# A change to a kernel

A Trainium2 kernel in raw Bass. Each change is traced through the code before it is run; then its result is given, and at the end why.

## The inputs

From the reference program:

~~~python
kernel_name = 'mk_gnn_resnorm_d2_gnn_r8_93a449'
~~~

The reference program's inputs, by name, type and shape:

~~~text
x: float32 [12500, 64]
src: int32 [400000]
dst: int32 [400000]
edge_attr_16: float32 [400000, 16]
L0_gnn_W0: float32 [64, 64]
L0_gnn_b0: float32 [64]
L0_gnn_W1: float32 [64, 64]
L0_gnn_b1: float32 [64]
L0_gnn_W2: float32 [64, 64]
L0_gnn_b2: float32 [64]
L1_gnn_W_edge: float32 [64, 16]
L1_gnn_b_edge: float32 [64]
L1_gnn_W1: float32 [64, 64]
L1_gnn_b1: float32 [64]
L1_gnn_gamma: float32 [64]
L1_gnn_beta: float32 [64]
L1_gnn_W2: float32 [64, 64]
L1_gnn_b2: float32 [64]
~~~

## The kernel

This version passes the check below. Parts that the changes do not touch are left out, as marked.

~~~python
import math
from collections import namedtuple
from contextlib import ExitStack
import concourse.bass as bass
from concourse import mybir
F32 = mybir.dt.float32
BF16 = mybir.dt.bfloat16
F16 = mybir.dt.float16
F8 = mybir.dt.float8e4
I32 = mybir.dt.int32
U16 = mybir.dt.uint16
ALU = mybir.AluOpType
ACT = mybir.ActivationFunctionType
AX = mybir.AxisListType
P = 128
NODES, EDGES, D, EDIM = 12500, 400000, 64, 16
LAYERS = 3
BLOCKS = -(-NODES // P)
FULL_BLOCKS = NODES // P
REST = NODES - FULL_BLOCKS * P
WIN = 512
WB = WIN // P
WINDOWS = -(-BLOCKS // WB)
PADDED = WINDOWS * WB
TILES = EDGES // P
UNIT = 5
GRAN = 2 * UNIT
# ... lines 28 to 33 stand in the diff
BIG = 1.0e6
HALF = WIN // 2
OCTET = 8
QUAD = 4
QCOLS = QUAD * BLOCKS
PIECES = 7
PB = BLOCKS // PIECES
UNIT_COUNT = 16.0
LO_SCALE = 2048.0
RUN = 16
RUNS = EDGES // RUN
PAD_ROW = RUNS
RUNS_PER_ITEM = P // RUN
SPREAD = 5.0
STAGES = 4
TURN_AT = 40
FIND_AT = 104
ITEM_COST = {4: (31, 16), 2: (19, 8), 1: (14, 6)}
NODE_COST = 4
Item = namedtuple("Item", "half octet at width d0 k")
Octet = namedtuple("Octet", "half index quads begin end")
# ... lines 55 to 69 left out
ORDER = list(range(HALVES - 1, -1, -1))
ITEMS = [item for half in ORDER for item in plan_half(half)]
CHUNKS = -(-len(ITEMS) // P)
SLOTS = CHUNKS * P
# ... lines 74 to 104 left out
D0_SPLIT, K_SPLIT = 50 * P, 35 * P
def plan_runs():
# ... lines 107 to 113 left out
    for begin, number, width, d0, k, half in groups:
        cut = D0_SPLIT - begin
        if 0 < cut < number:
            runs += [[begin, 1, 1, cut, width, d0, 0], [D0_SPLIT, 1, 1, number - cut, width, d0, cut]]
        elif (runs and runs[-1][3:5] == [number, width] and runs[-1][5] + runs[-1][2] * width == d0 and runs[-1][6] == 0
                and begin != D0_SPLIT and d0 % HALF):
# ... lines 120 to 123 left out
    for run in runs:
        last = merged[-1] if merged else None
        if last and run[2] * run[4] == HALF and last[2:5] == run[2:5] and last[5] - last[1] * HALF == run[5] and run[0] != D0_SPLIT:
# ... lines 127 to 131 left out
SETS = [(0, 1), (1, 2)] + [(c, min(c + 15, CHUNKS)) for c in range(2, CHUNKS, 15)]
NEAR = SETS[-1][0]
FIRST_SET = {a: n for n, (a, b) in enumerate(SETS)}
SET_OF = [n for n, (a, b) in enumerate(SETS) for c in range(a, b)]
TURN_BEFORE = {c * P + TURN_AT: c + 1 for c in range(CHUNKS - 1)}
FIND_BEFORE = {max(0, (a - 2)) // 4 * P + FIND_AT: n for n, (a, b) in enumerate(SETS) if n >= 2}
# ... lines 138 to 181 left out
BUCKETS = SORTED * BLOCKS + 1
RANK_EVERY = 4
RANKS = BLOCKS // RANK_EVERY
STREAMS = 4
HOTS = 9
AHEAD = 5
RANK_NODES, RANK_LATE = 7, 17
# ... lines 189 to 223 left out
CHUNK_TILES = 8
# ... lines 225 to 239 left out
    after = next((d for d in range(least, NODES) if edges_before(d)[0] - edges_before(d)[1] >= end), NODES)
# ... lines 241 to 267 left out
def gnn_kernel(nc, x, src, dst, dst_rows, edge_runs, edge_recs, attr, w_l0, b_l0, w_edge, b_edge, w1, b1, gamma, beta,
               w2, b2, out):
    ctx = ExitStack()
    with ctx:
# ... lines 272 to 275 left out
        def sem(name):
            return ctx.enter_context(nc.semaphore(name))
# ... lines 278 to 280 left out
        extremes = nc.dram_tensor("extremes", (2, FOLD * (TILES // FOLD)), F32, kind="Internal").ap()
        degrees = nc.dram_tensor("degrees", (STRIPS, PADDED, P), F32, kind="Internal").ap()
        counts = nc.dram_tensor("counts", (WINDOWS, 2, P, BLOCKS * HALF // 4), I32, kind="Internal").ap()
        src_key = sb("src_key", [P, GRANULES * GRAN], I32)
# ... lines 285 to 287 left out
        tmp = sb("tmp", [P, PADDED, D])
# ... lines 289 to 294 left out
        keys_i = wide[:, 0:KEYS].bitcast(I32)
        digit_i = wide[:, KEYS:2 * KEYS].bitcast(I32)
        src_lo = hid_row[:, KEYS:2 * KEYS]
        src_hi = tmp_row[:, 0:KEYS]
        win_words = [wide[:, h * (BLOCKS * HALF // 4):(h + 1) * (BLOCKS * HALF // 4)].bitcast(I32) for h in range(2)]
        win_counts = [w.bitcast(F8).rearrange("p (b d) -> p b d", d=HALF) for w in win_words]
        piece_words = wide[:, 0:BLOCKS * WIN // 4].bitcast(I32).rearrange("p (k h n) -> p k h n", k=PIECES, h=2)
# ... lines 302 to 311 left out
        lo_cols = hid_row[:, 0:SLOTS // 2].bitcast(F16)
# ... lines 313 to 325 left out
        stat = sb("stat", [P, 4, PADDED])
# ... lines 327 to 329 left out
        ident = sb("ident", [P, P])
        idx = sb("idx", [P, 2, UNIT], I32)
# ... lines 332 to 345 left out
        FC = TILES // FOLD
        feat_row = feat[:, :, :].rearrange("p b f -> p (b f)")
        fold = feat_row[0:FOLD, 0:FC * P].bitcast(I32)
        near_i = feat_row[:, 0:NEAR * P].bitcast(I32).rearrange("p (c e) -> p c e", e=P)
        near = feat_row[:, 0:NEAR * P].rearrange("p (c e) -> p c e", e=P)
        ext = agg_a[0:FOLD, 0:3 * (FC + 1)].rearrange("p (n c) -> p n c", n=3)
        d0_row, d0_rest = tmp_row[0:FOLD, 0:D0_SPLIT], src_key[0:FOLD, 0:SLOTS - D0_SPLIT].bitcast(F32)
        k_row, k_rest = hid_row[0:1, 0:K_SPLIT], dst_key[0:1, 0:SLOTS - K_SPLIT]
        under = hid_row[:, SLOTS // 2 + 2 * P * 8:SLOTS // 2 + 2 * P * 8 + 15 * FC].rearrange("p (c e) -> p c e", e=FC)
        def d0_cells(a, b):
            return d0_row[:, a:b] if b <= D0_SPLIT else d0_rest[:, a - D0_SPLIT:b - D0_SPLIT]
        def k_cells(a, b):
            return k_row[:, a:b] if b <= K_SPLIT else k_rest[:, a - K_SPLIT:b - K_SPLIT]
# ... lines 359 to 363 left out
        rows_b = hid_row[:, 0:BLOCKS * P // 2].bitcast(F16).rearrange("p (b f) -> p b f", f=P)
        layer_rows = [rows_f16, rows_b, rows_f16]
        x1_two = rows_b
        pow_row = sb("pow_row", [1, P + 4])
        onehot_h = onehot[:, :, :, :].rearrange("p s k n -> p (s k n)").bitcast(F16)
        onehot_f = onehot[:, :, :, :].rearrange("p s k n -> p (s k n)").bitcast(F32)
        in_rows = onehot_f[0:BLOCKS, 0:STRIPS * P].rearrange("b (s p) -> b s p", s=STRIPS)
        def onehot_cols(at, n):
            return onehot_f[:, at:at + n]
        work = onehot_cols(STRIPS * P, 2 * WB * D).rearrange("p (s b f) -> p s b f", s=2, b=WB)
        stage = onehot_cols(0, STAGES * 2 * P).bitcast(I32).rearrange("p (s r n) -> p s r n", s=STAGES, n=2 * RUN)
        TEMP = STAGES * 2 * P
        lo_i, hi_i = (onehot_cols(TEMP + n * 2 * P, 2 * P).bitcast(I32).rearrange("p (s r n) -> p s r n", s=2, n=RUN) for n in range(2))
        lo_f, key_f = (onehot_cols(TEMP + (2 + n) * 2 * P, 2 * P).rearrange("p (s r n) -> p s r n", s=2, n=RUN) for n in range(2))
        lo_f2, key_f2 = (onehot_cols(TEMP + (2 + n) * 2 * P, 2 * P).rearrange("p (s e) -> p s e", s=2) for n in range(2))
        FREE = TEMP + 8 * P
        ident16 = onehot_cols(FREE, P // 2).bitcast(F16)
        d0_col, k_col, tile_col, near_col, first_col = (onehot_cols(FREE + P // 2 + n * CHUNKS, CHUNKS) for n in range(5))
        tile_i, near_ci = (onehot_cols(FREE + P // 2 + n * CHUNKS, CHUNKS).bitcast(I32) for n in (5, 6))
        shift = spare[0:FOLD, 0:2 * FOLD].bitcast(F32)
        run_idx = spare[:, RUN_AT:RUN_AT + 2 * RUNS_PER_ITEM * CHUNKS].bitcast(I32).rearrange("p (c j) -> p c j", j=RUNS_PER_ITEM)
# ... lines 385 to 390 stand in the diff
        w_d = sb("w_d", [P, LAYERS, D])
        flag = sb("flag", [1, 1], I32)
        norm_l = sb("norm_l", [P, PADDED])
        g_ext = rows16[0:WINDOWS, :, :, :].rearrange("p s k n -> p (s k n)").bitcast(F32)[:, 0:4 * GRANULES].rearrange("p (n g) -> p n g", n=4)
        iota_g = agg_b[0:WINDOWS, 0:GRANULES]
        lims = agg_a[0:WINDOWS, 100:106]
        tri = agg_a[0:WINDOWS, 110:110 + WINDOWS + 1]
        bounds = sb("bounds", [1, WINDOWS, 4], I32)
        lo_hot = onehot[:, :, :, 0:P]
        rows16_f = rows16[:, :, :, :].rearrange("p s k n -> p (s k n)").bitcast(F32)
        keys_a, keys_b = rows16_f[:, 0:KEYS_A], hid_row[:, BLOCKS * P // 2:BLOCKS * P // 2 + RANKED - KEYS_A]
        key_i = feat_row[:, 0:RANKED].bitcast(I32)
        key_hi, key_sum = feat_row[:, RANKED:2 * RANKED], feat_row[:, 2 * RANKED:3 * RANKED]
        def keys_of(a, b):
            return keys_a[:, a:b] if b <= KEYS_A else keys_b[:, a - KEYS_A:b - KEYS_A]
        hots = HOTS - 2
        bucket_hot = [onehot_cols(TEMP + n * BLOCKS, BLOCKS).bitcast(F16) for n in range(hots)]
        bucket_hot += [wide[:, BLOCKS * P + n * BLOCKS:BLOCKS * P + (n + 1) * BLOCKS].bitcast(F16) for n in range(HOTS - hots)]
        ranked = onehot_cols(TEMP + hots * BLOCKS, 2 * BLOCKS).bitcast(F16).rearrange("p (s c) -> p s c", s=2)
        taken = [onehot_cols(at, GRAN * RECORD).rearrange("p (t r) -> p t r", r=RECORD) for at in (TEMP + (hots + 2) * BLOCKS, FREE + P // 2 + 2 * P)]
        before_of, after_of = (onehot_cols(FREE + P // 2 + n * P, P).bitcast(F16).rearrange("p (s e) -> p s e", s=2) for n in range(2))
        base_row = hid_row[0:1, SLOTS // 2:SLOTS // 2 + 2 * BUCKETS].rearrange("o (s c) -> o s c", s=2)
# ... lines 413 to 431 left out
        g_attr = rows16_f[0:UNIT * EDIM, 0:ATTR_RING * P].rearrange("p (s e) -> p s e", s=ATTR_RING)
        c_attr = rows16_f[:, ATTR_RING * P:(ATTR_RING + 2) * P].rearrange("p (s e) -> p s e", s=2)
        AT = (ATTR_RING + 2) * P
        c_lo_i = rows16_f[:, AT:AT + 2 * CHUNK_TILES].bitcast(I32).rearrange("p (s k) -> p s k", s=2)
        c_dst = rows16_f[:, AT + 2 * CHUNK_TILES:AT + 4 * CHUNK_TILES].rearrange("p (s k) -> p s k", s=2)
        c_lo = rows16_f[:, AT + 4 * CHUNK_TILES:AT + 5 * CHUNK_TILES].bitcast(F16).rearrange("p (s k) -> p s k", s=2)
        c_flat = rows16_f[:, 1024:1024 + 2 * CHUNK_TILES * EDIM].rearrange("p (s r) -> p s r", s=2)
        ident16_e = rows16_f[:, AT + 6 * CHUNK_TILES:AT + 6 * CHUNK_TILES + P // 2].bitcast(F16)
        tmp16 = tmp_row.bitcast(F16)
        c_hot = tmp16[:, 0:2 * CHUNK_TILES * WIN].rearrange("p (s k n) -> p s k n", s=2, k=CHUNK_TILES)
        g_hot = onehot_h[:, 0:HOT_RING * UNIT * UNIT_NODES].rearrange("p (s k n) -> p s k n", s=HOT_RING, k=UNIT)
        g_base = tmp_row[:, CHUNK_TILES * WIN:CHUNK_TILES * WIN + len(BASES)]
        base_check = hid_row[0:1, BLOCKS * P // 2 + 28:BLOCKS * P // 2 + 28 + len(BASES)]
        banks = pb("banks", [P, 8, WIN])
        acc_a, acc_b, node_ps, edge0_ps, edge1_ps, small_ps, deg_ps, in_ps = (banks[:, n, :] for n in range(8))
        edge_ps = [edge0_ps, edge1_ps]
        octet_ps = [banks[:, 2 * n:2 * n + 2, :] for n in range(2)]
        out_ps, in_sum_ps = banks[:, 4, 0:QCOLS], banks[:, 7, 0:HALF]
        turn_ps = banks[:, 6, :].rearrange("p (s n e) -> p s n e", s=2, n=2)
        d0_ps, k_ps = ([banks[:, 2 * n + m, 0:CHUNKS] for m in range(2)] for n in range(2))
        search_ps = [small_ps, in_ps]
        acc_d = [banks[:, 0, :], banks[:, 1, :]]
        agg_d = [agg_a, agg_b]
        rank_ps = [banks[:, n, 0:BUCKETS] for n in (3, 4, 6, 7)]
        g_acc, c_acc, g_ps = [banks[:, 0, :], banks[:, 1, :]], banks[:, 2, :], banks[:, 3, 0:UNIT * D]
        c_ps, lo_ps = [banks[:, 4, :], banks[:, 5, :]], banks[:, 6, :]
        turned_ps, hidden_ps = banks[:, 7, 0:P], banks[0:D, 7, :]
# ... lines 459 to 464 stand in the diff
        s_zero = sem("s_zero")
        s_iota = sem("s_iota")
        s_rows_d0 = sem("s_rows_d0")
        s_rows_k = sem("s_rows_k")
        s_d0 = sem("s_d0")
        s_k = sem("s_k")
        s_fmax = sem("s_fmax")
        s_back = sem("s_back")
        s_rank = sem("s_rank")
        s_search = sem("s_search")
        s_tile = sem("s_tile")
        s_near = [sem(f"s_near{n}") for n in range(len(SETS))]
        s_find = sem("s_find")
        s_stage = [sem(f"s_stage{n}") for n in range(STAGES)]
        s_unpack = sem("s_unpack")
        s_turned = sem("s_turned")
        s_cols = sem("s_cols")
        s_ext = sem("s_ext")
        s_extb = sem("s_extb")
        s_extw = sem("s_extw")
# ... lines 485 to 540 left out
        s_dexp_in = sem("s_dexp_in")
        s_dexp = sem("s_dexp")
        class EdgeSems:
            def __init__(self, n):
                self.idx = [sem(f"s_idx{n}_{s}") for s in range(2)]
                self.rows = [[sem(f"s_rows{n}_{s}_{i}") for s in range(2)] for i in range(LAYERS if n == 0 else 1)]
                self.read = n < LAYERS and [sem(f"s_read{n}_{s}") for s in range(2)]
                self.attr = n == LAYERS and [sem(f"s_attr{n}_{s}") for s in range(2)]
                self.hot = [sem(f"s_onehot{n}_{s}") for s in range(2)]
                self.sum = [sem(f"s_sum{n}_{s}") for s in range(2)]
                self.ea = n == LAYERS and [sem(f"s_ea{n}_{s}") for s in range(2)]
                self.msg = n == LAYERS and [sem(f"s_msg{n}_{s}") for s in range(2)]
                self.p1 = n == LAYERS and [sem(f"s_p1{n}_{s}") for s in range(2)]
                self.r1 = n == LAYERS and [sem(f"s_r1{n}_{s}") for s in range(2)]
                self.p2 = n == LAYERS and [sem(f"s_p2{n}_{s}") for s in range(2)]
                self.p3 = n == LAYERS and [sem(f"s_p3{n}_{s}") for s in range(2)]
                self.win = sem(f"s_win{n}")
                self.agg = sem(f"s_agg{n}")
                self.node = sem(f"s_node{n}")
                self.nodec = sem(f"s_nodec{n}")
                self.fwin = n == LAYERS and sem(f"s_fwin{n}")
# ... lines 562 to 568 stand in the diff
        s_step, STEP0 = s_used, len(MARKS)
        PIECE_MARK, RANK_MARK, NODE_MARK = plan_marks()
        s_rowf, ROWF0 = s_unpack, CHUNKS
        s_rowi, ROWI0 = s_find, len(SETS)
        s_put, PUT0 = s_near[2:4], [16 * (b - a) for a, b in SETS[2:4]]
        PUT_END = [PUT0[s] + 16 * GRAN * len(range(s, RANKED // GRAN, 2)) for s in range(2)]
        s_take, TAKE0 = [s_load, s_w], [32, 16 * (6 * LAYERS + 2 + CHUNK_TILES + 6)]
        s_base, BASE0 = s_iota, 2
        s_x1two, X1TWO0 = s_fmax, 1
        s_tail, TAIL0 = s_rows_d0, 2
        s_grow = [*gathered_sems.rows[0], *gathered_sems.rows[1], *gathered_sems.rows[2]]
        s_gattr = [*gin_sems.attr, *gin_sems.idx]
        s_rec = [*gathered_sems.idx, *gathered_sems.read]
        s_gea, s_gmsg = gin_sems.ea
        s_ghi, s_glo = gin_sems.p1
        s_ghot, s_gused = gin_sems.hot
        s_prep, s_lo = gin_sems.r1
        s_src, s_far = gin_sems.p2
        s_turnc, s_cattr = gin_sems.p3
        s_cmsg, s_chi = gathered_sems.hot
        s_clo, s_chot = gathered_sems.sum
        s_cused, s_ended = gin_sems.sum
        s_xagg, s_xnode, s_xnodec = gathered_sems.agg, gathered_sems.node, gathered_sems.nodec
        s_flat, s_link, s_bases = s_hist[0], s_gdeg, s_deg
        block = ctx.enter_context(nc.Block())
        FIRST_AT, END_AT, AHEAD_AT, WORK_AT = 22, 48, 74, 100
        def limits(engine, w):
            first = engine.value_load(bounds[0:1, bass.ds(w, 1), 0], min_val=0, max_val=WINDOWS * GRANULES)
            end = engine.value_load(bounds[0:1, bass.ds(w, 1), 1], min_val=1, max_val=WINDOWS * GRANULES)
            return first, end
        def steps_ahead(engine, w):
            return engine.value_load(bounds[0:1, bass.ds(w, 1), 2], min_val=0, max_val=WINDOWS * GRANULES)
        def steps_before(engine, n):
            if n in (0, GIN):
                return 0
            return engine.value_load(bounds[0:1, WINDOWS - 1, 1:2], min_val=1, max_val=WINDOWS * GRANULES) * n
        def windows_before(n):
            return 0 if n == GIN else n * WINDOWS
        def granule(engine, j, ahead):
            return nc.s_assert_within(engine.snap(j - ahead), 0, GRANULES - 1, skip_runtime_bounds_check_because="bounds are clamped")
        def slot(n):
# ... lines 610 to 619 stand in the diff
                    sp.dma_start(w_a[part * D:(part + 1) * D, n, 0:D], w_l0[n]).then_inc(s_w, 16)
                    sp.dma_start(w_d[part * D:(part + 1) * D, n, :], w_l0[n]).then_inc(s_w, 16)
                sp.dma_start(w_b[0:D, n, 0:D], w_l0[n]).then_inc(s_w, 16)
                sp.dma_start(bias[:, n, :], b_l0[n].to_broadcast([P, D])).then_inc(s_w, 16)
            for part in range(2):
                sp.dma_start(w1_a[part * D:(part + 1) * D, :], w1).then_inc(s_w, 16)
            for k in range(CHUNK_TILES):
                sp.dma_start(w_edge_blk[k * EDIM:(k + 1) * EDIM, k, :], w_edge).then_inc(s_w, 16)
            sp.dma_start(w2_sb[0:D, :], w2).then_inc(s_w, 16)
            sp.dma_start(bias[:, LAYERS, :], b_edge.to_broadcast([P, D])).then_inc(s_w, 16)
            sp.dma_start(w2_sb[D:D + 1, :], b2).then_inc(s_w, 16)
            for n, v in enumerate((b1, gamma, beta)):
                sp.dma_start(cols[:, n:n + 1], v).then_inc(s_w, 16)
            sp.wait_ge(s_ext, 1)
            for n in range(2):
                sp.dma_start(extremes[n:n + 1, :].rearrange("o (p t) -> p (o t)", p=FOLD), ext[:, n, 0:FC]).then_inc(s_extb, 16)
            sp.wait_ge(s_zero, 2)
            sp.dma_start(counts[WINDOWS - 1, 1, :, :], win_words[1]).then_inc(s_store[1], 16)
            sp.wait_ge(s_search, len(SETS))
            sp.wait_ge(s_k, 2)
            sp.dma_start(src_key[:, 0:TILES], src).then_inc(s_load, 16)
            sp.dma_start(dst_key[:, 0:TILES].bitcast(I32), dst).then_inc(s_load, 16)
            def store_in_row(n):
                sp.wait_ge(s_inrow, n + 1)
                sp.dma_start(degrees[:, 2 * ORDER[n]:2 * ORDER[n] + 2, :].rearrange("s b p -> s (b p)"),
                             in_row[0:P:STRIP, :]).then_inc(s_instore, 16)
# ... lines 646 to 660 left out
            def fill(n):
                words = sorted_recs[0:BUCKET_ROW[SORTED], :].rearrange("(p r) w -> p (r w)", p=P)
                a, b = n * KEYS_A, min((n + 1) * KEYS_A, BUCKET_ROW[SORTED] * RECORD // P)
                sp.dma_start(words[:, a:b], rows16_f[:, 0:b - a]).then_inc(s_fill, 16)
            done = 0
            for n, half in enumerate(ORDER):
                if n == 2:
                    sp.wait_ge(s_zero, 3)
# ... lines 669 to 672 left out
                if n == EXTREMES_TURN:
                    sp.wait_ge(s_extb, 32)
                    sp.wait_ge(s_find, len(SETS))
# ... lines 676 to 689 left out
                sp.dma_start(counts[half // 2, half % 2, :, :], win_words[half % 2]).then_inc(s_store[half % 2], 16)
# ... lines 691 to 787 left out
        def _(pool):
# ... lines 789 to 796 left out
            def item_rows(runs, which):
                for begin, halves, groups, number, width, d0, k in runs:
                    end = begin + halves * groups * number
                    if which == 0:
                        levels = [[-HALF, halves], [width, groups], [0, number]]
                        last = G.iota(d0_cells(begin, end), [l for l in levels if l[1] > 1] or levels[2:], base=d0, channel_multiplier=0, **exact)
                    elif number > 1 or k:
                        last = G.iota(k_cells(begin, end), [[0, halves * groups], [RUNS_PER_ITEM, number]], base=k * RUNS_PER_ITEM, channel_multiplier=0, **exact)
# ... lines 805 to 807 left out
            item_rows(early, 0).then_inc(s_rows_d0, 1)
            G.memset(shift[:, :], 0.0).then_inc(s_tri, 1)
            G.memset(ident[:, :], 0.0).then_inc(s_tri, 1)
            pool.wait_ge(s_tri, 2)
            G.affine_select(out=shift[:, :], in_=shift[:, :], pattern=[[-1, FOLD]], compare_op=ALU.not_equal,
                            fill=1.0, base=1, channel_multiplier=1).then_inc(s_tri, 1)
            G.affine_select(out=ident[:, :], in_=ident[:, :], pattern=[[-1, P]], compare_op=ALU.not_equal,
                            fill=1.0, base=0, channel_multiplier=1).then_inc(s_tri, 1)
            item_rows(late, 0)
            G.memset(d0_cells(len(ITEMS), SLOTS), 2.0 * NODES).then_inc(s_rows_d0, 1)
# ... lines 818 to 824 left out
            item_rows(late, 1).then_inc(s_rows_k, 1)
            G.iota(iota_key, [[1, QCOLS]], base=0, channel_multiplier=0, **exact)
            G.iota(iota_lots, [[1, P], [0, LOTS]], base=0, channel_multiplier=0, **exact).then_inc(s_rows_k, 1)
# ... lines 828 to 831 left out
            def near_rows(n):
                pool.wait_ge(s_tile, n + 1)
                if n == len(SETS) - 1:
                    pool.wait_ge(s_find, SET_OF[CHUNKS - NEAR - 1] + 1)
                for c in range(*SETS[n]):
                    G.indirect_dma_start(out=near_i[:, c % NEAR, :], out_offset=None, in_=dst_rows[:, :],
# ... lines 838 to 853 left out
            for n in range(2, len(SETS)):
# ... lines 855 to 857 left out
            for c in range(2 * len(SETS) - 2, CHUNKS):
                item_edges(c)
            def rank_tables():
                pool.wait_ge(s_turned, CHUNKS)
# ... lines 862 to 871 left out
                for w, tiles in enumerate([*BUCKET_TILES, LATER_TILES]):
                    cells = slice(w * BLOCKS, min((w + 1) * BLOCKS, BUCKETS))
                    G.iota(base_row[:, 0, cells], [[tiles * P, cells.stop - cells.start]], base=BUCKET_ROW[w], channel_multiplier=0, **exact)
                    last = G.memset(base_row[:, 1, cells], tiles * P / 2)
                last.then_inc(s_base, 1)
            def put_records():
                for g in range(RANKED // GRAN):
                    pool.wait_ge(s_take[g % 2], TAKE0[g % 2] + 16 * (g // 2 + 1))
                    for n in range(2):
                        pool.wait_ge(s_rowi, ROWI0 + g * 2 + n + 1)
                        for k in range(UNIT):
                            t = (g * 2 + n) * UNIT + k
                            G.indirect_dma_start(out=sorted_recs[:, :], out_offset=bass.IndirectOffsetOnAxis(ap=keys_of(t, t + 1).bitcast(I32), axis=0),
# ... lines 885 to 929 left out
        def _(dve):
            chain = [s_chain, 0]
            def link(ins):
                chain[1] += 1
                ins.then_inc(chain[0], 1)
                dve.wait_ge(chain[0], chain[1])
            V = nc.vector
            V.memset(w_a[:, :, :], 0.0)
            V.memset(w_edge_blk[:, :, :], 0.0)
            V.memset(bounds[:, :, :], 0)
            V.memset(src_key[:, TILES:], 0)
            V.memset(zeros16[:, :], 0.0)
            V.memset(k_row, 0.0)
            V.memset(k_rest, 0.0)
            link(V.memset(w_b[:, :, :], 0.0))
            V.memset(w_b[D:D + 1, :, D:D + 1], 1.0).then_inc(s_memset, 1)
            dve.wait_ge(s_memset, 1)
            V.memset(ones_f[:, :], 1.0)
            V.memset(ones16[:, :], 1.0)
            V.memset(ones_col[:, :], 1.0)
            V.memset(ones_h[:, :], 1.0).then_inc(s_ident, 1)
# ... lines 951 to 962 stand in the diff
            V.tensor_reduce(ext[:, 1, 0:FC], fold3, axis=AX.X, op=ALU.min).then_inc(s_ext, 1)
            dve.wait_ge(s_back, 1)
            before_col = scale[0:FOLD, 6:7]
            V.tensor_copy(before_col, small_ps[0:FOLD, FC:FC + 1])
            link(V.tensor_tensor(steps[:, 0:FC], ext[:, 0, 0:FC], small_ps[0:FOLD, 0:FC], ALU.subtract))
            def rank(a, b):
                V.tensor_scalar(d0_cells(a, b), d0_cells(a, b), before_col, None, ALU.is_ge).then_inc(s_rank, 1)
            def over_cells(col, a, b, n):
                return col[:, a:b].rearrange("p (c o) -> p c o", o=1).to_broadcast([P, b - a, n])
            def find_tile(n):
                a, b = SETS[n]
                dve.wait_ge(s_search, n + 1)
                found = search_ps[n % 2][:, 0:(b - a) * (FC + 1)].rearrange("p (c t) -> p c t", t=FC + 1)
                link(V.tensor_tensor(under[:, 0:b - a, :], found[:, :, 0:FC], over_cells(d0_col, a, b, FC), ALU.is_lt))
                link(V.tensor_reduce(tile_col[:, a:b], under[:, 0:b - a, :], axis=AX.X, op=ALU.add))
                link(V.tensor_tensor(tile_col[:, a:b], tile_col[:, a:b], found[:, :, FC], ALU.add))
                link(V.tensor_scalar(tile_col[:, a:b], tile_col[:, a:b], float(TILES - 1), None, ALU.min))
                V.tensor_copy(tile_i[:, a:b], tile_col[:, a:b]).then_inc(s_tile, 1)
                V.scalar_tensor_tensor(out=first_col[:, a:b], in0=tile_col[:, a:b], scalar=float(RUNS_PER_ITEM), in1=k_col[:, a:b],
                                       op0=ALU.mult, op1=ALU.add)
            def find_runs(n):
                a, b = SETS[n]
# ... lines 985 to 999 left out
                if c >= 2:
                    dve.wait_ge(s_turned, c - 1)
                edges_src, edges_dst = stage[:, c % STAGES, :, 0:RUN], stage[:, c % STAGES, :, RUN:2 * RUN]
                V.tensor_scalar(lo_i[:, s], edges_src, P - 1, None, ALU.bitwise_and)
                V.tensor_scalar(hi_i[:, s], edges_src, P.bit_length() - 1, None, ALU.logical_shift_right)
                link(V.tensor_scalar(key_f[:, s], edges_dst, d0_col[:, c:c + 1], float(BLOCKS), ALU.subtract, ALU.mult))
                V.tensor_copy(lo_f[:, s], lo_i[:, s])
                V.tensor_tensor(key_f[:, s], key_f[:, s], hi_i[:, s], ALU.add).then_inc(s_unpack, 1)
            dve.wait_ge(s_rows_d0, 1)
            dve.wait_ge(s_d0, 1)
            V.tensor_copy(d0_col[:, 0:2], d0_ps[0][:, 0:2])
            rank(0, 2 * P)
            dve.wait_ge(s_k, 1)
            link(V.tensor_copy(k_col[:, 0:2], k_ps[0][:, 0:2]))
            dve.wait_ge(s_iota, 2)
            find_tile(0)
            find_tile(1)
            dve.wait_ge(s_d0, 2)
            V.tensor_copy(d0_col[:, 2:CHUNKS], d0_ps[1][:, 2:CHUNKS])
            rank(2 * P, D0_SPLIT)
# ... lines 1020 to 1033 stand in the diff
                link(V.tensor_scalar(keys_i, src_key[:, :], P.bit_length() - 1, None, ALU.logical_shift_right))
                link(V.tensor_copy(src_hi, keys_i))
            def number(n):
                return pow_row[:, n:n + 1]
            X_MAX, W_MAX, S_MAX, BOUND, POWER, SCALE, UNSCALE, B_MAX = 0, 1, 4, 5, 6, 7, 8, 9
            E_BOUND, E_ATTR, E_WEIGHT, E_BIAS, UNCOUNTED, OUTSIDE, FULL, LARGE, FAR, ANY = 12, 13, 14, 15, 16, 17, 18, 20, 21, 12
            def edge_bounds():
                dve.wait_ge(s_load, 32)
                V.memset(dst_key[:, TILES:], -1.0)
                V.tensor_copy(dst_key[:, 0:TILES], dst_key[:, 0:TILES].bitcast(I32))
                V.tensor_scalar(win_base[:, :], iota_win[:, 0:WINDOWS], float(WIN), None, ALU.mult)
                V.memset(e_max[:, TILES:], -1.0)
                link(V.memset(e_min[:, TILES:], BIG))
                link(V.tensor_scalar(lims[:, 1:2], lims[:, 0:1], float(WIN), None, ALU.add))
                dve.wait_ge(s_extw, 32)
                dve.wait_ge(s_fill, FILL0 + 16 * FILLS)
                V.tensor_reduce(g_ext[:, 0, :], e_max.rearrange("p (g t) -> p g t", t=GRAN), axis=AX.X, op=ALU.max)
                link(V.tensor_reduce(g_ext[:, 1, :], e_min.rearrange("p (g t) -> p g t", t=GRAN), axis=AX.X, op=ALU.min))
                dve.wait_ge(s_tri, 7)
                greatest, least = (g_ext[0:1, n, GRANULES - len(BASES):] for n in range(2))
                over, under = (g_ext[0:1, 2 + n, 0:len(BASES)] for n in range(2))
# ... lines 1055 to 1103 left out
            def power(bound):
                link(V.tensor_scalar(number(BOUND), bound, 2.0 ** -100, None, ALU.max))
                link(V.tensor_scalar(number(POWER).bitcast(I32), number(BOUND).bitcast(I32), 0x7F800000, None, ALU.bitwise_and))
# ... lines 1107 to 1115 left out
            for n in range(len(ITEMS)):
# ... lines 1117 to 1131 left out
                if n in LOT_FROM:
# ... lines 1133 to 1139 left out
                    if item.width != SINGLE:
                        cells = item.width * BLOCKS
                        of = slice(n % KEY_RING, n % KEY_RING + size)
                        V.tensor_tensor(key_ring[:, s, 0:size * cells].rearrange("p (n j e) -> p n j e", n=size, e=2),
                                        iota_key[:, 0:cells].rearrange("p (o j e) -> p o j e", o=1, e=2).to_broadcast([P, size, cells // 2, 2]),
                                        key_cols[:, of, :].rearrange("p n (o e) -> p n o e", o=1).to_broadcast([P, size, cells // 2, 2]),
# ... lines 1146 to 1177 left out
            def split(n):
# ... lines 1179 to 1182 left out
            def layer_norm(signal, back, count):
# ... lines 1184 to 1188 left out
                V.tensor_scalar(stat[:, 2, 0:BLOCKS], stat[:, 1, 0:BLOCKS], 1.0 / D, LN_EPS, ALU.mult, ALU.add).then_inc(signal, 1)
# ... lines 1190 to 1209 left out
            def rank_to(slots):
                while done[0] < min(slots, RANKED):
                    t = done[0]
                    a, b = rank_columns(t)
                    if t == 0:
                        dve.wait_ge(s_turned, CHUNKS)
# ... lines 1216 to 1223 left out
                    if t % UNIT == UNIT - 1:
                        dve.wait_ge(s_rowf, ROWF0 + t + 1)
                        unit = keys_of(t + 1 - UNIT, t + 1)
                        V.tensor_scalar(unit.bitcast(I32), unit, float(SORTED_ROWS - 1), 0.0, ALU.min, ALU.max).then_inc(s_rowi, 1)
# ... lines 1228 to 1237 left out
            def next_scale(n):
                turn = (n * WINDOWS) * RANKS
                rank_to(turn + RANK_NODES)
# ... lines 1241 to 1250 left out
                rank_to(turn + RANK_LATE)
# ... lines 1252 to 1254 left out
            def finish_window(m):
# ... lines 1256 to 1261 left out
                turn = m * RANKS + (RANK_LATE if i == 0 and n < LAYERS - 1 else RANK_NODES)
                rank_to(turn)
# ... lines 1264 to 1268 left out
                rank_to(turn + 1)
                link(V.tensor_scalar(h, h, 0.0, -1.0, ALU.max, ALU.add))
                rank_to(turn + 3)
                dve.wait_ge(s_dexp, m + 1)
                link(V.tensor_tensor(t, t, h, ALU.add))
                if n < LAYERS - 1:
                    link(V.tensor_tensor(t, t, across(norm_o, b), ALU.mult))
                    rank_to(turn + 4)
                    rows = layer_rows[n + 1]
                    split_rows(rows, b).then_inc(s_drows, 1)
                    rank_to(turn + 5)
# ... lines 1280 to 1285 left out
                rank_to(turn + 4)
# ... lines 1287 to 1289 left out
                rank_to(turn + 5)
# ... lines 1291 to 1293 left out
                rank_to(turn + 8)
# ... lines 1295 to 1300 left out
                rank_to(turn + 9)
# ... lines 1302 to 1344 left out
            def gathered_layer(n):
                if n == 0:
# ... lines 1347 to 1361 left out
                    split(0)
# ... lines 1363 to 1374 left out
                if n < LAYERS - 1:
# ... lines 1376 to 1378 left out
                    split(n + 1)
# ... lines 1380 to 1383 left out
            def sorted_edge_sums():
                def prepare(j):
# ... lines 1386 to 1388 left out
                    ints = recs[:, j % REC_RING, 0:tiles, :].bitcast(I32)
# ... lines 1390 to 1435 left out
                V.tensor_copy(ident16_e, ident[:, :])
# ... lines 1437 to 1517 left out
        def _(act):
# ... lines 1519 to 1553 left out
                if c >= SINGLES // P:
                    at = c * P % KEY_RING
                    last = A.copy(key_cols[:, at:at + P, :], turn_ps[:, c % 2, 1, :].rearrange("p (n o) -> p n o", o=1).to_broadcast([P, P, 2]))
                last.then_inc(s_cols, 1)
            def in_degrees(n):
                act.wait_ge(s_insum, n + 1)
                if n:
                    act.wait_ge(s_instore, 16 * n)
                A.copy(in_row, in_sum_ps).then_inc(s_inrow, 1)
            scan_words = attr.rearrange("u k p -> (u k p)").rearrange("(p c) -> p c", p=P)
            def load_scan(k):
                act.dma_start(scan[k % 2], scan_words[:, k * SCAN:(k + 1) * SCAN]).then_inc(s_scan[k % 2], 16)
            def scan_attributes(h):
                k = h - 1
                if h == 0:
                    act.wait_ge(s_bounds, 1)
                    load_scan(0)
                    load_scan(1)
                    return
                if k >= 1 and k + 1 < SCANS:
                    act.wait_ge(s_scanned, SCANNED0 + k)
# ... lines 1575 to 1580 stand in the diff
                hook, other = divmod(n - SCAN_FROM, SCAN_EVERY)
                if 0 <= hook <= SCANS and other == 0:
                    scan_attributes(hook)
                turn = ORDER.index(o.half)
                if o.index == 0 and turn:
                    act.wait_ge(s_store[o.half % 2], 16 * ((turn + 1) // 2))
                    if turn >= 2:
                        act.wait_ge(s_insum, turn - 1)
                for at in range(o.begin, o.end):
                    if at in TURN_BEFORE:
                        columns(TURN_BEFORE[at])
                act.wait_ge(s_used, MARK_AT[o.end - 1])
                d0 = o.index * OCTET
                counted = octet_ps[n % 2][:, 0:o.quads, 0:QCOLS].rearrange("p q (c b) -> p b q c", b=BLOCKS)
                A.activation(win_counts[o.half % 2][:, :, d0:d0 + o.quads * QUAD].rearrange("p b (q c) -> p b q c", c=QUAD), counted,
                             ACT.Copy, scale=UNIT_COUNT, saturate=False).then_inc(s_evac, 1)
                if o.index == IN_AFTER and turn:
                    in_degrees(turn - 1)
            in_degrees(HALVES - 1)
            act.wait_ge(s_degc, 1)
            A.activation(stat[:, 1, 0:BLOCKS], stat[:, 0, 0:BLOCKS], ACT.Sqrt).then_inc(s_sqrt, 1)
            for m, (n, i, w) in enumerate(DENSE):
                cells = halves_of(w) * HALF
# ... lines 1604 to 1607 left out
                A.copy(agg_d[m % 2][:, 0:cells], acc_d[m % 2][:, 0:cells]).then_inc(s_dagg, 1)
# ... lines 1609 to 1616 left out
            def sorted_node_windows():
# ... lines 1618 to 1638 left out
                def src_hot(j):
                    c = CHUNKS_S[j]
                    cells = (len(c.blocks) * c.tiles - CHUNK_TILES // 2) * P
                    act.wait_ge(s_lo, 2 * j + 2)
                    A.activation(c_far[:, 0:cells], lo_ps[:, 0:cells], ACT.Abs, bias=iota_p[:, 1:2]).then_inc(s_far, 1)
# ... lines 1644 to 1646 left out
                    A.activation(c_src[:, j % 2, 1, 0:cells], c_far[:, 0:cells], ACT.Relu, bias=ones_col[:, :], scale=-1.0).then_inc(s_far, 1)
# ... lines 1648 to 1720 left out
        def _(pe):
            M = nc.tensor.matmul
            def columns_of(cells, into, a, b, signal):
                for c in range(a, b):
                    last = M(into[:, c:c + 1], cells(c * P, (c + 1) * P)[0:1, :], ones_f[0:1, 0:1], start=True, stop=True)
                last.then_inc(signal, 1)
            def search(n):
                a, b = SETS[n]
# ... lines 1729 to 1731 left out
                for c in range(a, b):
                    at = (c - a) * (FC + 1)
                    last = M(search_ps[n % 2][:, at:at + FC + 1], d0_cells(c * P, (c + 1) * P), ext[:, 2, :], start=True, stop=True)
                last.then_inc(s_search, 1)
            def turn(c):
                pe.wait_ge(s_unpack, c + 1)
                if c:
                    pe.wait_ge(s_cols, c)
                M(turn_ps[:, c % 2, 0, :], lo_f2[:, c % 2, :], ident[:, :], start=True, stop=True)
                M(turn_ps[:, c % 2, 1, :], key_f2[:, c % 2, :], ident[:, :], start=True, stop=True).then_inc(s_turned, 1)
            def set_limits():
                pe.wait_ge(s_lims, 1)
                M(small_ps[0:1, 0:WINDOWS + 1], lims[:, 4:5], tri[:, :], start=True, stop=True)
                M(small_ps[0:1, 32:32 + WINDOWS], lims[:, 4:5], tri[:, 0:WINDOWS], start=True, stop=False)
                M(small_ps[0:1, 32:32 + WINDOWS], lims[:, 5:6], ident[0:WINDOWS, 0:WINDOWS], start=False, stop=True).then_inc(s_bps, 1)
            pe.wait_ge(s_ident, 1)
            pe.wait_ge(s_rows_d0, 1)
            columns_of(d0_cells, d0_ps[0], 0, 2, s_d0)
            pe.wait_ge(s_tri, 4)
            pe.wait_ge(s_fmax, 1)
            M(small_ps[0:FOLD, 0:FC + 1], shift[:, :], ext[:, 0, :], start=True, stop=True).then_inc(s_back, 1)
            pe.wait_ge(s_memset, 1)
# ... lines 1754 to 1767 stand in the diff
            def out_degrees(n):
                o = OCTETS[n]
                pe.wait_ge(s_evac, n + 1)
                for q in range(o.quads):
                    d0 = o.index * OCTET + q * QUAD
                    M(out_ps.rearrange("p (b d) -> p b d", d=QUAD), ident16[:, :], win_counts[o.half % 2][:, :, d0:d0 + QUAD],
                      start=False, stop=False)
            def in_degrees(n, a, b):
                for c in range(a, b):
                    strip = c % STRIPS * STRIP
                    last = M(in_sum_ps[strip:strip + STRIP, :], ones_h[:, :], win_counts[ORDER[n] % 2][:, c, :],
                             start=(c < STRIPS), stop=(c >= BLOCKS - STRIPS), tile_position=(0, strip))
                if b == BLOCKS:
                    last.then_inc(s_insum, 1)
            for n, o in enumerate(OCTETS):
                half_turn = ORDER.index(o.half)
                if n >= 2:
                    pe.wait_ge(s_evac, n - 1)
                fresh = [True, True]
                for i in range(o.begin, o.end):
                    if i in TURN_BEFORE:
                        turn(TURN_BEFORE[i])
                    if i == BOUNDS_AT:
                        set_limits()
                    if i == X_AT + X_STEP:
                        pe.wait_ge(s_top, 1)
                        pe.wait_ge(s_bounds, 1)
                        for c in range(4):
                            last = M(top_ps[:, c * P:(c + 1) * P], scale[:, 2 + c:3 + c], ident[:, :], start=True, stop=True)
# ... lines 1797 to 1830 left out
            def degree_rows():
                pe.wait_ge(s_inback, 16)
                for s in range(STRIPS):
                    M(small_ps[:, 384:384 + BLOCKS], in_rows[:, s, :], ident[0:BLOCKS, 0:BLOCKS], start=(s == 0), stop=(s == STRIPS - 1))
                pe.wait_ge(s_flagin, 2)
                M(small_ps[0:1, 0:P], scale[:, 3:4], ident[:, :], start=True, stop=True)
                M(small_ps[0:1, P:2 * P], scale[:, 4:5], ident[:, :], start=True, stop=True)
# ... lines 1838 to 1845 left out
            def rank_turn(t):
                into, sign = rank_ps[t % STREAMS], t % 2
                if STREAMS <= t < RANKED + STREAMS:
                    a, b = rank_columns(t - STREAMS)
                    pe.wait_ge(s_rowf, ROWF0 + t - STREAMS + 1)
                    last = M(into[:, a:b], after_of[:, sign, :], bucket_hot[(t - STREAMS) % HOTS][:, 0:b - a], start=False, stop=True,
# ... lines 1852 to 1854 left out
                if t < RANKED:
                    a, b = rank_columns(t)
                    pe.wait_ge(s_bhot, BHOT0 + t + 1)
                    M(into[:, a:b], before_of[:, sign, :], bucket_hot[t % HOTS][:, 0:b - a], start=False, stop=True,
# ... lines 1859 to 1861 left out
            for m, (n, i, w) in enumerate(DENSE):
# ... lines 1863 to 1865 left out
                for k in range(PIECES):
# ... lines 1867 to 1883 left out
                    if i == 1 and n < LAYERS - 1:
                        if k == 1:
                            pe.wait_ge(s_max, n + 1)
                            M(top_ps[:, 0:P], scale[:, 6:7], ident[:, :], start=True, stop=True).then_inc(s_maxt, 1)
# ... lines 1888 to 1897 left out
            def edge_sums(n):
# ... lines 1899 to 1904 left out
                with nc.tensor.Fori(0, WINDOWS) as w:
# ... lines 1906 to 1909 left out
                    if n == GIN:
                        pe.wait_ge(e.fwin, w + (wb + 1))
                        for b in range(WB):
                            M(acc_b[0:D, b * P:(b + 1) * P], feat_win[:, b, :], ident[:, :], start=False, stop=False)
# ... lines 1914 to 1942 left out
            def sorted_edge_sums():
                def fresh(acc, w):
                    M(acc, zeros16[:, 0:P], zeros16[:, :], start=True, stop=False)
                    for b in range(WB):
                        M(acc[0:D, b * P:(b + 1) * P], feat[:, w * WB + b, :], ident[:, :], start=False, stop=False)
# ... lines 1948 to 1985 left out
                def turn_attr(j):
# ... lines 1987 to 1993 left out
                    M(turned_ps[0:tiles * EDIM, :], c_flat[:, j % 2, 0:tiles * EDIM], ident[:, :], start=True, stop=True).then_inc(s_turnc, 1)
# ... lines 1995 to 2086 left out
def kernel(x, src, dst, edge_attr_16, L0_gnn_W0, L0_gnn_b0, L0_gnn_W1, L0_gnn_b1, L0_gnn_W2, L0_gnn_b2,
# ... lines 2088 to 2091 left out
    laid_out = {
# ... lines 2093 to 2095 left out
        "dst_rows": np.asarray(dst).reshape(TILES, P),
# ... lines 2097 to 2119 left out
~~~

## The check

Each version is built for the chip and then run in the instruction-level simulator with its race detector on. The run must end, and the outputs must be finite and agree with the reference within bounds. A version can fail by a data race, a semaphore race, a deadlock, NaN or inf, wrong values, a read of memory that it has not written, or a refusal by the build. The simulator fills memory that was never written with NaN and refuses most reads of bytes that still belong to an earlier tile.

## Change 1, to the kernel above

~~~diff
--- before.py
+++ after.py
@@ -28,6 +28,7 @@
 GRANULES = -(-TILES // GRAN)
 UNITS = TILES // UNIT
 FOLD = 125
+FOLD_SPLIT = 62
 HIDDEN = 64 * 3
 ROW = 256
 LN_EPS, BN_EPS = 1e-5, 1e-5
@@ -385,6 +386,7 @@
         iota_run = sb("iota_run", [P, RUNS_PER_ITEM])
         ones_h = sb("ones_h", [P, STRIP], F16)
         in_row = wide[:, BLOCKS * P:BLOCKS * P + HALF]
+        d0_square, k_square = (in_row[0:CHUNKS, n * P:(n + 1) * P] for n in range(2))
         ones_f = sb("ones_f", [1, P])
         ones16 = sb("ones16", [P, 1], BF16)
         ones_col = sb("ones_col", [P, 1])
@@ -459,6 +461,7 @@
         top_ps, pow_ps = small_ps[0:1, :], small_ps[:, 0:2]
         def last_ps(w):
             return banks[:, w % 4, 0:WB * D]
+        s_square = [sem(f"s_square{n}") for n in range(2)]
         s_load = sem("s_load")
         s_w = sem("s_w")
         s_fold = sem("s_fold")
@@ -562,7 +565,7 @@
         GIN = LAYERS
         gathered_sems, gin_sems = EdgeSems(0), EdgeSems(GIN)
         es = [gathered_sems] * LAYERS + [gin_sems]
-        s_fill, FILL0 = s_fold, 16
+        s_fill, FILL0 = s_fold, 32
         s_scan, SCAN0 = [s_extb, s_extw], [32, 32]
         s_scanned, SCANNED0 = s_back, 1
         s_bhot, BHOT0 = s_pair, len(LOT_LIST)
@@ -610,10 +613,11 @@
             item, lot = ITEMS[n], LOT_OF[n]
             s, at, cells = lot % LOT_BUFFERS, n - LOT_LIST[lot].begin, item.width * BLOCKS
             return item, lo_ring[:, s, :, at], key_ring[:, s, at * cells:(at + 1) * cells]
+        fold_rows = dst_rows.rearrange("(f t) e -> f (t e)", f=FOLD)
         @block.sync
         def _(sp):
-            sp.dma_start(fold, dst_rows.rearrange("(f t) e -> f (t e)", f=FOLD)).then_inc(s_fold, 16)
-            sp.wait_ge(s_fold, 16)
+            sp.dma_start(fold[0:FOLD_SPLIT, :], fold_rows[0:FOLD_SPLIT, :]).then_inc(s_fold, 16)
+            sp.wait_ge(s_fold, 32)
             sp.wait_ge(s_memset, 1)
             for n in range(LAYERS):
                 for part in range(2):
@@ -951,12 +955,8 @@
             steps = ext[:, 2, :]
             link(V.memset(steps[:, FC:FC + 1], float(FC)))
             V.memset(steps[0:1, FC:FC + 1], 0.0)
-            for h in (1, 0):
-                V.memset(win_words[h], 0).then_inc(s_zero, 1)
-            V.memset(stat[:, 3, :], 0.0)
-            V.memset(rows16_f.bitcast(I32), -2 ** 31).then_inc(s_zero, 1)
             fold3 = fold.rearrange("p (t e) -> p t e", e=P)
-            dve.wait_ge(s_fold, 16)
+            dve.wait_ge(s_fold, 32)
             link(V.tensor_reduce(ext[:, 0, 0:FC], fold3, axis=AX.X, op=ALU.max))
             link(V.tensor_reduce(ext[:, 0, FC:FC + 1], ext[:, 0, 0:FC], axis=AX.X, op=ALU.max))
             V.tensor_scalar(ext[:, 0, FC:FC + 1], ext[:, 0, FC:FC + 1], 1.0, None, ALU.add).then_inc(s_fmax, 1)
@@ -1020,14 +1020,19 @@
             rank(D0_SPLIT, SLOTS)
             find_runs(0)
             find_runs(1)
+            for h in (1, 0):
+                V.memset(win_words[h], 0).then_inc(s_zero, 1)
+            V.memset(stat[:, 3, :], 0.0)
+            V.memset(rows16_f.bitcast(I32), -2 ** 31).then_inc(s_zero, 1)
             dve.wait_ge(s_k, 2)
             link(V.tensor_copy(k_col[:, 2:CHUNKS], k_ps[1][:, 2:CHUNKS]))
-            for n in range(2, len(SETS)):
+            for n in range(2, len(SETS) - 1):
                 find_tile(n)
             dve.wait_ge(s_rows_k, 2)
             dve.wait_ge(s_tri, 4)
             V.tensor_copy(ident16[:, :], ident[:, :]).then_inc(s_ident, 1)
             unpack(0)
+            find_tile(len(SETS) - 1)
             def src_digits():
                 link(V.tensor_scalar(digit_i, src_key[:, :], P - 1, None, ALU.bitwise_and))
                 V.tensor_copy(src_lo, digit_i)
@@ -1575,6 +1580,14 @@
                     load_scan(k + 1)
                 act.wait_ge(s_scan[k % 2], SCAN0[k % 2] + 16 * (k // 2 + 1))
                 A.activation(scan[k % 2], scan[k % 2], ACT.Abs, accum_out=scan_sums[:, k:k + 1]).then_inc(s_scanned, 1)
+            def square(cells, into, split, signal):
+                act.dma_start(into[0:split, :], cells(0, split * P)[0:1, :].rearrange("o (c e) -> o c e", e=P)).then_inc(signal, 16)
+                act.dma_start(into[split:CHUNKS, :], cells(split * P, SLOTS)[0:1, :].rearrange("o (c e) -> o c e", e=P)).then_inc(signal, 16)
+            act.dma_start(fold[FOLD_SPLIT:FOLD, :], fold_rows[FOLD_SPLIT:FOLD, :]).then_inc(s_fold, 16)
+            act.wait_ge(s_rows_d0, 2)
+            square(d0_cells, d0_square, D0_SPLIT // P, s_square[0])
+            act.wait_ge(s_rows_k, 1)
+            square(k_cells, k_square, K_SPLIT // P, s_square[1])
             columns(0)
             act.wait_ge(s_zero, 2)
             for n, o in enumerate(OCTETS):
@@ -1754,14 +1767,14 @@
             columns_of(k_cells, k_ps[0], 0, 2, s_k)
             search(0)
             search(1)
-            pe.wait_ge(s_rows_d0, 2)
-            columns_of(d0_cells, d0_ps[1], 2, CHUNKS, s_d0)
-            pe.wait_ge(s_rows_k, 1)
-            columns_of(k_cells, k_ps[1], 2, CHUNKS, s_k)
+            pe.wait_ge(s_square[0], 32)
+            M(d0_ps[1], d0_square, ident[0:CHUNKS, 0:CHUNKS], start=True, stop=True).then_inc(s_d0, 1)
+            pe.wait_ge(s_square[1], 32)
+            M(k_ps[1], k_square, ident[0:CHUNKS, 0:CHUNKS], start=True, stop=True).then_inc(s_k, 1)
             for n in range(2, len(SETS)):
                 search(n)
+            turn(0)
             pe.wait_ge(s_ident, 2)
-            turn(0)
             pe.wait_ge(s_tri, 6)
             pe.wait_ge(s_tile, len(SETS))
             M(out_ps, zeros16[:, 0:P], zeros16[:, 0:QCOLS], start=True, stop=False)
~~~

### Trace

1. Hunks in order.
   - `FOLD_SPLIT = 62`.
   - `d0_square` and `k_square`: two P-wide views of `in_row`, on CHUNKS partitions.
   - `s_square`: two new semaphores.
   - `FILL0` goes from 16 to 32 on `s_fold`.
   - The SP load of `fold` is cut to rows 0..61, and the waits become 32.
   - DVE: the memsets of `win_words`, `stat[:, 3]` and `rows16_f` move after `find_runs(1)`. The last `find_tile` moves after `unpack(0)`.
   - ACT: it loads fold rows 62..124, then `square` copies row 0 of `d0_cells` and `k_cells` by DMA.
   - PE: two matmuls against `ident` replace the one-column loops, into `d0_ps[1]` (bank 1) and `k_ps[1]` (bank 3). `turn(0)` moves ahead of the wait on `s_ident`.

2. Fold load. TILES = 3125, FOLD = 125, FC = 25, so the two parts hold 62 and 63 rows of 25*128 words. Each adds 16 to `s_fold`. The readers wait for 32, which only both completions can give. Could a fill increment stand in for one of them? SP issues fills only after its own `sp.wait_ge(s_fold, 32)`, and `FILL0` is now 32. The counts agree.

3. Scratch space. BLOCKS = 98. Each `win_words` half is 98*256/4 = 6272 columns, so the two end at 12544 = BLOCKS*P, where `in_row` begins. Two squares of 128 columns fill HALF = 256. Their next writer is `A.copy(in_row, in_sum_ps)`, deep in the octet loop and past `columns(0)`, which depends on `turn(0)`. PE issues that turn after both square matmuls. The `win_words` memsets do not touch these columns.

4. Matmul shapes. `M(d0_ps[1], d0_square, ident[0:CHUNKS, 0:CHUNKS])` has contraction CHUNKS, a stationary operand of 128 columns and an output of [128, CHUNKS]. This is a transpose by identity, so column c gets cells c*P..c*P+127. `k_rest` lives in a `dst_key` tile of about 3130 columns, which puts CHUNKS near 59 at most, below 128. `ident` is covered by PE's earlier `pe.wait_ge(s_tri, 4)`. `s_d0` and `s_k` still reach 2, and d0 and k use different banks.

5. What does the d0 copy read? `cells(0, split * P)[0:1, :]` with split = D0_SPLIT // P = 50 reads `d0_row[0:1, 0:6400]`, starting at cell 0. The removed `columns_of(d0_cells, d0_ps[1], 2, CHUNKS, s_d0)` read from cell 2*P = 256 on. Cells 0..255 are therefore a new read at this point.

6. Who writes cells 0..255? Pool's early `item_rows` comes first, and `s_rows_d0` at 2 covers it. DVE then overwrites them in place: `rank` does `V.tensor_scalar(d0_cells(a, b), d0_cells(a, b), before_col, None, ALU.is_ge)`, called as `rank(0, 2 * P)`. `d0_row` is `tmp_row[0:FOLD, ...]`, so partition 0 is among the rows written.

7. Is that write ordered after the DMA's read? Before `rank(0, 2 * P)` DVE has waited for `s_fold` 32, `s_back` 1, `s_rows_d0` 1 and `s_d0` 1.
   - `s_d0` reaches 1 from PE's `columns_of(d0_cells, d0_ps[0], 0, 2, s_d0)`, which runs before PE waits on `s_square[0]`.
   - `s_back` comes from a PE matmul behind `s_tri` 4 and `s_fmax`.
   - ACT's fold DMA feeds `s_fold`, but ACT issues it before the square copies.

   None of these carries the completion of the square DMA. Only `dve.wait_ge(s_d0, 2)` does, through `pe.wait_ge(s_square[0], 32)`, and DVE reaches it after `rank(0, 2 * P)`.

8. Is the read ordered after the write instead? ACT's printed wait before the copy is `act.wait_ge(s_rows_d0, 2)`, raised by Pool. In the printed Pool code before that increment, the wait is `pool.wait_ge(s_tri, 2)`, on Pool's own memsets. Nothing there depends on `s_rank` or on a later DVE step. Lines 1519 to 1553 of ACT are partly left out, but a wait on `s_rank` there is not visible. The two accesses have no order either way.

9. Does it matter that columns 0 and 1 of `d0_ps[1]` are discarded? DVE copies only `d0_ps[1][:, 2:CHUNKS]`, and `d0_col[:, 0:2]` comes from `d0_ps[0]`. The stale or ranked value is therefore harmless and finite, and the results would be right. A conflicting read and write of the same bytes remains, and the race detector checks exactly that. On the Trainium skill's architecture page, engines run in parallel and synchronize only through semaphores, so unsynced concurrent access to one memory is a real hazard.

10. The upper part: cells 256 and up are ranked only after `s_d0` 2. That increment follows the matmul that waited for both d0 copies (16 + 16). The Trainium skill's DMA page says that the full increment is what shows that the data has landed. This half is closed.

11. The k copy: `k_cells` has no in-place rewrite in the printed code. `lo_cols` shares `hid_row` with `k_row`, and ACT's `columns(0)` needs `turn(0)`, which PE issues after `s_square[1]` 32. SP overwrites `src_key` and `dst_key` only after `sp.wait_ge(s_k, 2)`. Both are ordered.

12. Moved memsets. SP waits `s_zero` 2 before storing `win_words[1]`, and 3 at `n == 2`. ACT's `s_zero` 2 comes after `columns(0)`, whose `unpack(0)` DVE issues after the memsets. No cycle arises.

13. `turn(0)` before `s_ident` 2 reads `ident`, not `ident16`, and waits `s_unpack` 1. DVE reaches `unpack(0)` before the last `find_tile`, and PE has already issued all searches. Could Pool's last `near_rows` block item 0's edges? The tail loop from `2 * len(SETS) - 2` suggests that items 0 and 1 were issued earlier, but those lines are left out. `turn_ps` is bank 6 and the search banks are 5 and 7, so there is no bank clash.

14. Operand forms. The square DMA pairs a [50, 128] destination with a [1, 50, 128] source. Whether the builder accepts the extra unit dimension is not shown by the printed lines. Both sides are SBUF, and the source partition comes from dim 0.

15. Weighing. The unordered pair in steps 5 to 9 is present on every schedule, as the semaphore graph has no path between the square copy of cells 0..255 and `rank(0, 2 * P)`. The smaller doubts are the DMA shape and the hidden Pool order. The forecast is a data race on `d0_row[0, 0:256]` between ACT's DMA read and DVE's in-place rank.

Verdict before the run: it fails with a data race (chance of passing: 10 in 100).

### Result

The version failed with a data race.

~~~text
RaceCondition: Single-core race (core 0)
WRITE(tmp) without proper synchronization with prior op READ(tmp) that updates s_square0 to 16, but this WRITE only waited on s_square0 >= 0. The prior op is SDMA packets on HWDGE queue of Activation (qActDynamicHW) engines 0,1,2,3,4,5,6,7,8,9 (#1 on engine 0).
Prior Instruction I-40380 : ACT DMACopy wait:S[s_rows_d0]>=2 out=[dt.float32@wide_set+12544:[[12800, 50], [1, 1], [1, 128]]] in=[dt.float32@tmp_set:[[6400, 1], [128, 50], [1, 128]]] queue=qActDynamicHW mode=Copy oob_is_err=True cce_op=AluOpType.bypass single_packet=False ant_dge_precooked=False  update:S[s_square0]+=16
Current Instruction I-16089 : DVE TensorScalarPtr out=[dt.float32@tmp_set:[[6400, 125], [1, 256]]] in=[dt.float32@tmp_set:[[6400, 125], [1, 256]], dt.float32@scale_set+6:[[8, 125], [1, 1]]] op0=AluOpType.is_ge reverse0=False op1=AluOpType.bypass reverse1=False apply_transpose=False is_tensor_scalar_addr=False is_scalar_tensor_tensor=False is_tensor_tensor_scan=False negate_second_output=False  update:S[s_rank]++1
~~~

## Trying a fix

Steps 5 to 8 found this fault. The message's READ(tmp) is the `s_square0` copy of 50 rows of 128, starting at cell 0; its WRITE is `rank(0, 2 * P)` on 256 cells. Waiting for `s_rank` 1 before the copy orders the pair; step 11 clears the k copy.

~~~diff
--- before.py
+++ after.py
@@ -1586,4 +1586,5 @@
             act.dma_start(fold[FOLD_SPLIT:FOLD, :], fold_rows[FOLD_SPLIT:FOLD, :]).then_inc(s_fold, 16)
             act.wait_ge(s_rows_d0, 2)
+            act.wait_ge(s_rank, 1)
             square(d0_cells, d0_square, D0_SPLIT // P, s_square[0])
             act.wait_ge(s_rows_k, 1)
~~~

The copy now reads cells 0 to 255 after DVE has ranked them; columns 0 and 1 of the product are still discarded. Later `s_rank` increments follow `s_d0` 2, which needs the copy, so they come after the wait. No cycle shows: the first rank needs ACT only for the fold load, issued earlier. The builder has already accepted the DMA shape. The remaining risk is a second fault in hidden Pool or ACT lines. Chance of passing: 82 in 100.

The patched version passed the check.

The run bears out the forecast: with `act.wait_ge(s_rank, 1)` the race is gone and no second fault shows; the patched version was not run on a chip. The patch cures the fault with more order than needed, since the upper d0 cells and the k copy, next in ACT's program, wait too. A DVE wait for `s_square[0]` 32 before that rank would also order the pair; that version was not run.

## Why change 1 failed

The deciding rule is the message's: a compute engine's write needs a wait, direct or through other engines, that covers the completion of an earlier DMA read of the same bytes on an HWDGE queue. Before the change, PE's bulk loop read d0 from column 2 on, and `s_d0` 1, which DVE awaited before its first rank, covered the separate reads of columns 0 and 1.

On a chip (not run) the torn cells would reach only columns 0 and 1 of `d0_ps[1]`. They are finite, multiplied by zero elsewhere, and DVE copies only `2:CHUNKS`, so by the code only the checker objects.

The trace in hindsight. Steps 5 to 7 decided it, and they hold. Step 8 closed the other direction only as far as the printed lines of Pool and ACT go; the message confirms the pair. It calls lines 1519 to 1553 of ACT partly left out, but all of them are left out. Recounts agree: 3125 / 125 = 25, 98 * 128 = 12544 (the message's offset in `wide_set`), and banks 1 and 3 for the outputs.

Step 14's doubt is settled: the failing run built and issued the copy with the unit dimension in place. Step 13 rested on left-out Pool lines; the patched version keeps that order and passes. Steps 3 and 11 used the partly unprinted body of `columns`.

To carry over. When per-column reads are replaced by one bulk copy, compare the cells read before and after, and check that each write to the added cells is ordered either before the copy or after the copy's completion.
